# A change to a kernel

A Trainium2 kernel in raw Bass. Each change is traced through the code before it is run; then its result is given, and at the end why.

## The inputs

The reference program's inputs, by name, type and shape:

~~~text
x: float32 [8, 192, 64, 64]
L0_conv_w1: float32 [24, 192]
L0_conv_b1: float32 [24]
L0_conv_a1: float32 [1]
L0_conv_w2: float32 [24, 192]
L0_conv_b2: float32 [24]
L0_conv_a2: float32 [1]
L0_conv_wa: float32 [192, 192]
L0_conv_ba: float32 [192]
L0_conv_aa: float32 [1]
L1_conv_m0: float32 [192, 3, 1]
L1_conv_m1: float32 [192, 3, 3]
L1_conv_m2: float32 [192, 3, 3]
L1_conv_m3: float32 [192, 1, 3]
L1_conv_b0: float32 [192, 3, 1]
L1_conv_b1: float32 [192, 3, 1]
L1_conv_b2: float32 [192, 3, 1]
L1_conv_b3: float32 [192, 1, 1]
L1_conv_f0: float32 [192, 3, 1]
L1_conv_f1: float32 [192, 3, 1]
L1_conv_f2: float32 [192, 3, 1]
~~~

## The kernel

This version passes the check below. Parts that the changes do not touch are left out, as marked.

~~~python
from contextlib import ExitStack
import concourse.bass as bass
from concourse import mybir
ALU = mybir.AluOpType
ACT = mybir.ActivationFunctionType
F32 = mybir.dt.float32
F16 = mybir.dt.float16
AX_X = mybir.AxisListType.X
B, C, HW = 8, 192, 64 * 64
CR = C // 8
P = 128
HALF = C // 2
N = 512
BLOCKS = HW // N
NT = N // P
MT = HW // P
PAIRS = MT // 2
MAXES = NT * BLOCKS
SUB = 32
VW = C + 2
EPS = 1e-5
LN2 = 0.6931471805599453
ESHIFT = 14 * LN2
BIG = 4096.0
PER_STEP = 3
START = 1
QK = BLOCKS
VB = PAIRS
BANKS = QK + VB
PW = P + C
COL_A, COL_AA, COL_M, COL_X, COL_H = range(5)
NCOLS = 5
STACK_DMAS = 5
SIDES = 2 * 3
SIDE_DMAS = 2
NORM_DMAS, CONST_DMAS = 3, 6
UC = 16
UNITS = C // UC
PER_H = UNITS // 2
HID = 3
HC = 1024
HALVES = 2 * UNITS
SLOTS = 4 * UNITS
# ... lines 44 to 50 stand in the diff
TANH_AT, SIGN_AT, SIZE_AT, RESULT_AT = (2, 6), (3, 7), (5, 9), (12, 15)
SPLIT_AT = (2, 6)
TURN_AT = 7
FIRST_COUNTS = (0, 0, 4, 4, 4, 4, 4, 3, 3, 3, 3)
IN_X = 4
V_LEAD = 5
FIRST_TILE = 2
FIRST_AT = (VB - V_LEAD + 1) // 2
M0, M1, M2, M3 = 0, 3, 12, 21
M1C, M2C, M3C = 24, 27, 30
M0R, M1R, M2R = 31, 32, 35
NM = 38
F0O, F1O, F2O = 0, 1, 2
NF = 3
B0, B1, B2, B3, B0O, B1O, B2O = 0, 3, 6, 9, 10, 11, 12
NB = 13
SETUP_STEPS = 9 + 2
GN1_STEPS = 12
GN2_STEPS = 18
MAX_STEPS = 6
STAT_STEPS = 7
QUARTERS = 4
SUM_AT = {(j, p): (1 - j // 2, j % 2 * 2 + i) for j in range(4) for i, p in enumerate((8, 14))}
SQUARE_AT = {at: (n // QUARTERS, n % QUARTERS)
             for n, at in enumerate([(j, p) for j in (4, 5, 6) for p in ((4, 8, 14) if j < 6 else (4, 8))])}
def tile_uses():
    uses = []
    for w in range(HALVES + 1):
        if w < HALVES:
            uses += [("h1", 2 * w), ("h1", 2 * w + 1)]
        if w >= 1:
            uses.append(("h3", w - 1))
        if w < HALVES:
            uses += [("h2", 2 * w), ("h2", 2 * w + 1)]
    return uses
USES = tile_uses()
SPOT = {use: n for n, use in enumerate(USES)}
def tile(kind, i):
    return FIRST_TILE + 2 * (SPOT[kind, i] % 3)
def tile_user(kind, i):
    n = SPOT[kind, i]
    return USES[n - 3] if n >= 3 else None
def max_tiles(p, first):
    if first:
        return list(range(sum(FIRST_COUNTS[:p]), sum(FIRST_COUNTS[:p + 1])))
    return list(range(min(PER_STEP * p, MAXES), min(PER_STEP * (p + 1), MAXES)))
def folded(c):
    return FOLD[c // 2 % 2]
def unfolded_before(c):
    return sum(not folded(i) for i in range(c))
def tail_unit(i, last):
    return i if last else ORDER[i]
def tails_in(j, at):
    return {p: 2 * j + k for k, p in enumerate(at) if 2 * j + k < UNITS}
def bank_of(n):
    return n % 4 if n < QK else n % 2
def bank_user(n):
    return max(n - 3, 0) if n < QK + 2 else n - 1
def own_banks(g):
    return 4 + 2 * (g % 2)
def out_bank(j, h):
    return own_banks(j if j + 1 < BLOCKS else j + 1) + 1 - h
def program(nc, x, wall, cols, g6, sel, eye, diag, mraw, fraw, braw, x2d, out):
    x_rows = x.rearrange("b c h w -> (b c) (h w)")
    out_rows = out.rearrange("b c h w -> (b c) (h w)")
    with ExitStack() as ctx:
        def sb(name, shape, dt=F32):
            return ctx.enter_context(nc.sbuf_tensor(name, shape, dt))
        def sem(name):
            return ctx.enter_context(nc.semaphore(name))
        xp = sb("xp", [P, 2, HW])
        kst = sb("kst", [P, HW], F16)
        qst = sb("qst", [P, HW], F16)
        v_sb = sb("v_sb", [P, MT, VW + C], F16)
        w_raw = sb("w_raw", [HALF + 1, 2, PW])
        w_s = sb("w_s", [HALF + 1, 2, PW])
        cols_sb = sb("cols_sb", [P, NCOLS])
        omac = sb("omac", [P, NCOLS])
        g6_sb = sb("g6_sb", [HALF, HALF])
        sel_sb = sb("sel_sb", [HALF, P + PER_H])
# ... lines 131 to 211 left out
        ps = ctx.enter_context(nc.psum_tensor("ps", [P, 8, N], F32))
# ... lines 213 to 263 left out
        t2_ready = sem("t2_ready")
        h2_ready = sem("h2_ready")
# ... lines 266 to 276 left out
        def settle(eng):
            eng.wait_ge(consts_in, CONST_DMAS * 16)
# ... lines 279 to 284 left out
        def _(sp):
# ... lines 286 to 320 left out
            def load_res(l, row, i, last):
                freed = sp.compute_val(l * (UNITS // XR) * 16 + i // XR * 16 + START)
                settle(sp)
# ... lines 324 to 328 left out
            def phase_a(l, row, proj):
# ... lines 330 to 346 left out
                else:
# ... lines 348 to 355 left out
                    for v in range(HALVES):
                        if v >= 1:
                            done = sp.compute_val(l * SLOTS + 2 * v + 2)
                            settle(sp)
# ... lines 360 to 375 left out
            def phase_b(b, row, row_next, l):
# ... lines 377 to 383 left out
                for j in range(BLOCKS):
# ... lines 385 to 397 left out
                    if j == BLOCKS - 1:
                        if l is not None:
                            read = sp.compute_val(l * SLOTS + SLOTS)
                            settle(sp)
                            sp.wait_ge(t0_ready, read)
                        summed_up = sp.compute_val(b * 4 * QUARTERS + 4 * QUARTERS)
                        settle(sp)
# ... lines 405 to 425 left out
        def _(pool):
# ... lines 427 to 506 left out
            def signed(l, i, last):
                logit = logits_of(tail_unit(i, last), last)
                now = pool.compute_val(l * UNITS + i + 1)
                settle(pool)
# ... lines 511 to 513 left out
            def root1(i):
                if i is None:
                    pool.wait_ge(gn1_step, 6)
                else:
                    spread = pool.compute_val(i * GN1_STEPS + 6)
                    settle(pool)
                    pool.wait_ge(gn1_step, spread)
                pool.tensor_tensor(rstd[:, :], gvar[:, :], minus_half[:, :], ALU.pow).then_inc(gn1_std, 1)
            def root2(l):
                spread = pool.compute_val(l * GN2_STEPS + 6)
                settle(pool)
                pool.wait_ge(gn2_step, spread)
                pool.tensor_tensor(rsnm[:, :, 0], gvar2[:, :], minus_half[:, :], ALU.pow).then_inc(gn2_std, 1)
            def phase_a(l, proj):
                pj = counter(l)
                now = 0 if proj else UNITS
                def queries(n):
# ... lines 531 to 534 left out
                    settle(pool)
                    pool.wait_ge(val_ready, ready)
                    pool.tensor_copy(parts, p_val[:, n % 2, :]).then_inc(qk_hi, 1)
                def values(v):
                    vals = p_val[:, v % 2, 0:2 * C].rearrange("p (k n) -> p k n", k=2)
                    ready = pool.compute_val(pj(BANKS, QK + v + 1))
                    settle(pool)
# ... lines 542 to 573 left out
            def moments(b, which):
                n = [3 * which]
                def step(ins):
# ... lines 577 to 579 left out
                    settle(pool)
                    pool.wait_ge(stat_step, done)
                summed_up = pool.compute_val(b * 4 * QUARTERS + 2 * QUARTERS * (which + 1))
                settle(pool)
# ... lines 584 to 591 left out
            def split_high(b, j):
                normalised = pool.compute_val(b * BLOCKS + j + 1 + START)
                turned = pool.compute_val(b * 2 * BLOCKS + 2 * j + START)
                settle(pool)
# ... lines 596 to 598 left out
            def split_low(b, j):
                cast = pool.compute_val(b * (BLOCKS - 1) + j + 1)
                settle(pool)
# ... lines 602 to 604 left out
            def phase_b(b, l):
                for j in range(BLOCKS):
# ... lines 607 to 610 left out
                    for p in range(PAIRS):
# ... lines 612 to 614 left out
                        if adds or subtracts or multiplies or (j >= 1 and p in SPLIT_AT):
                            lowered = pool.compute_val(b * BLOCKS * PAIRS + j * PAIRS + p + 2)
                            settle(pool)
# ... lines 618 to 638 left out
        def _(act):
# ... lines 640 to 664 left out
            def phase_a(l, proj):
# ... lines 666 to 673 left out
                def first_tanh(w, half=None):
# ... lines 675 to 678 left out
                    if w >= T0R:
                        act.wait_ge(h1_mm, l * SLOTS + 2 * (w - T0R) + 2)
# ... lines 681 to 690 left out
                def tanh(kind, c, dst, layer, before, after):
                    u, d, at = c // 4, c // 2 % 2, tile(kind, c)
                    act.wait_ge(before, l * SLOTS + c + 1)
# ... lines 694 to 720 left out
                for w in range(HALVES + (0 if proj else 3)):
# ... lines 722 to 730 left out
                    if w < HALVES:
                        for c in (2 * w, 2 * w + 1):
                            if c >= HR2:
                                act.wait_ge(h3_mm, l * HALVES + w)
                            tanh("h2", c, th2[:, c % HR2, :, :], 2, h2_mm, t2_ready)
# ... lines 736 to 748 left out
            def phase_b(b, l):
                aside = x4[0:HALF, 0, HC:2 * HC]
                quarter = HW // QUARTERS
                def sum_up(h, i):
                    if i == 0:
                        loaded = act.compute_val(b * 16 + 32)
                        settle(act)
# ... lines 756 to 758 left out
                def square_up(h, i):
                    if (h, i) == (0, 0):
                        known = act.compute_val(b * STAT_STEPS + 3)
                        settle(act)
# ... lines 763 to 791 left out
        def _(dve):
# ... lines 793 to 953 left out
            def phase_a(l, proj):
# ... lines 955 to 979 left out
                def gate(kind, c, t, col, before, after):
                    at = tile(kind, c)
                    dve.wait_ge(before, l * SLOTS + c + 1)
# ... lines 983 to 1007 left out
                settle(dve)
# ... lines 1009 to 1026 left out
                for w in range(HALVES + (0 if proj else 3)):
# ... lines 1028 to 1041 left out
                    if w < HALVES:
                        for c in (2 * w, 2 * w + 1):
                            if not folded(c):
                                gate("h2", c, th2[:, c % HR2, :, :], F2O, t2_ready, h2_ready)
# ... lines 1046 to 1053 left out
            def phase_b(b, l):
# ... lines 1055 to 1058 left out
                for j in range(BLOCKS):
# ... lines 1060 to 1065 left out
                    for p in range(PAIRS):
# ... lines 1067 to 1083 left out
                        if last and p == 2:
                            known = dve.compute_val(b * STAT_STEPS + STAT_STEPS)
                            settle(dve)
# ... lines 1087 to 1099 left out
        def _(pe):
# ... lines 1101 to 1110 left out
            def shifts(i):
                if i is None:
                    pe.wait_ge(gn1_step, GN1_STEPS)
                else:
                    scaled = pe.compute_val(i * GN1_STEPS + GN1_STEPS)
                    settle(pe)
# ... lines 1117 to 1149 left out
            def second_done(l, c):
                if folded(c):
                    return t2_ready, pe.compute_val(l * SLOTS + c + 1)
                return h2_ready, pe.compute_val(l * UNFOLDED + unfolded_before(c) + 1)
            def tile_free(l, kind, i):
# ... lines 1155 to 1157 left out
                if user[0] == "h1":
                    return h1_ready, pe.compute_val(l * SLOTS + user[1] + 1)
                if user[0] == "h2":
                    return second_done(l, user[1])
                return lu_ready, pe.compute_val(l * HALVES + user[1] + 1)
            def third_layer(l, w):
                u, at = w // 2, tile("h3", w)
                mixed, gated = second_done(l, 2 * w + 1)
                reader, read = tile_free(l, "h3", w)
                settle(pe)
                pe.wait_ge(mixed, gated)
                if tile_user("h3", w)[0] != "h2":
                    pe.wait_ge(reader, read)
# ... lines 1171 to 1180 left out
            def phase_a(l, proj):
# ... lines 1182 to 1209 left out
                def first_layer(s):
# ... lines 1211 to 1215 left out
                    tanh_done = pe.compute_val(l * SLOTS + s + 1)
                    reader, read = tile_free(l, "h1", s)
                    settle(pe)
                    pe.wait_ge(t0_ready, tanh_done)
                    pe.wait_ge(reader, read)
# ... lines 1221 to 1223 left out
                                            t0[64 * a:64 * a + 64, w % T0R, half, k * N:(k + 1) * N],
                                            start=True, stop=True)
                    ins.then_inc(h1_mm, 1)
                def second_layer(c):
                    u, at = c // 4, tile("h2", c)
                    gated = pe.compute_val(l * SLOTS + c + 1)
                    reader, read = tile_free(l, "h2", c)
                    settle(pe)
                    pe.wait_ge(h1_ready, gated)
                    if tile_user("h2", c) is None or tile_user("h2", c)[0] != "h1":
                        pe.wait_ge(reader, read)
                    for a in range(2):
                        for k in range(2):
                            ins = pe.matmul(ps[64 * a:64 * a + 64, at + k, :], w2[64 * k:64 * k + 64, u, :],
                                            th1[64 * k:64 * k + 64, c % HR1, a, :], start=True, stop=True)
                    ins.then_inc(h2_mm, 1)
                def first_two(g):
                    if g == 0:
                        for i in range(2):
                            pe.wait_ge(stacks_in[i], STACK_DMAS * 16)
                    if g >= 3:
                        pe.wait_ge(max_red, 2 * g - 4)
                    for m in (2 * g, 2 * g + 1):
                        pe.matmul(ps[:, 2 + 2 * (g % 3) + m % 2, :], qst[:, m // BLOCKS * P:(m // BLOCKS + 1) * P],
                                  kst[:, (m % BLOCKS) * N:(m % BLOCKS + 1) * N], start=True, stop=True
                                  ).then_inc(max_mm, 1)
                if l is None:
                    for n in range(QK):
                        qk_bank(n)
                    for v in range(VB):
                        value_bank(v)
                        if v >= VB // 2:
                            first_two(v - VB // 2)
                    for g in range(VB // 2, MAXES // 2):
                        first_two(g)
                    turn_max(0, 0)
                    pe.wait_ge(max_in, 16)
                    scores(0, 0)
                    scores(0, 1)
                    return
                pe.wait_ge(out_norm, l * BLOCKS + BLOCKS + START)
                pe.wait_ge(x2_ready, l * 2 * BLOCKS + 2 * BLOCKS - 2 + START)
                for h in range(2):
                    turn_out(BLOCKS - 1, h)
                if proj:
                    qk_bank(1)
                averages2(l, 0)
                averages2(l, 1)
                if proj:
                    qk_bank(2)
                pe.wait_ge(gn2_step, l * GN2_STEPS + 12)
                pe.matmul(ps[:, 6, 0:4 * PER_H], sel_sb[:, 0:P], own.rearrange("p q k -> p (q k)"), start=True,
                          stop=True).then_inc(gn2_mm, 1)
                if proj:
                    for n in range(3, QK):
                        qk_bank(n)
                if proj:
                    for v in range(V_LEAD):
                        value_bank(v)
                pe.wait_ge(set_gp, 3)
                def side_work(w, i):
                    v, m = V_LEAD + 2 * w + i, 2 * (w - FIRST_AT) + i
                    if proj and v < VB:
                        value_bank(v)
                    if proj and 0 <= m < MAXES:
                        first_max(m)
                    if proj and m == MAXES + 1:
                        turn_max(pj(BLOCKS, 0), 0)
                for w in range(HALVES + (0 if proj else 1)):
                    if w < HALVES:
                        first_layer(2 * w)
                        side_work(w, 0)
                        first_layer(2 * w + 1)
                    if w >= 1:
                        third_layer(l, w - 1)
                    if w < HALVES:
                        if proj and w == HALVES - 1:
                            pe.wait_ge(max_in, pj(BLOCKS * 16, 16))
                            scores(0, 0)
                        second_layer(2 * w)
                        side_work(w, 1)
                        second_layer(2 * w + 1)
                if proj:
                    pe.wait_ge(t2_ready, l * SLOTS + SLOTS - 1)
                    scores(0, 1)
            def phase_b(b, l):
                def max_tile(base, q_col, m, bank, evacuated):
                    if m >= 2:
                        pe.wait_ge(max_red, base + (m - 1))
                    elif evacuated is not None:
                        pe.wait_ge(out_norm, evacuated + START)
                    pe.matmul(ps[:, bank + m % 2, :], qst[:, q_col + m // BLOCKS * P:q_col + (m // BLOCKS + 1) * P],
                              kst[:, (m % BLOCKS) * N:(m % BLOCKS + 1) * N], start=True, stop=True
                              ).then_inc(max_mm, 1)
                for j in range(BLOCKS):
                    first, last = j == 0, j + 1 == BLOCKS
                    pairs = pe.compute_val(b * BLOCKS * PAIRS + j * PAIRS)
                    maxes = pe.compute_val(b * BLOCKS * MAXES + j * MAXES + MAXES)
                    blocks = pe.compute_val(b * BLOCKS + j)
                    q_col, q_next = j * N, j * N + N
                    mine, free = own_banks(j), own_banks(j + 1)
                    for p in range(PAIRS):
                        if p + 2 < PAIRS or not last:
                            pe.wait_ge(lo_ready, pairs + (p + 1))
                            if p + 2 == PAIRS:
                                pe.wait_ge(max_in, blocks * 16 + 32)
                            scores(q_col if p + 2 < PAIRS else q_next, p + 2)
                        else:
                            pe.wait_ge(lo_ready, pairs + (p + 1))
                        if p == 0 and first:
                            pe.wait_ge(v_done, b * VB + VB)
                            if l is not None:
                                pe.wait_ge(t2_ready, l * SLOTS + SLOTS)
                        if p == 0 and not first:
                            pe.wait_ge(x2_ready, b * 2 * BLOCKS + 2 * (j - 1) + START)
                        if last and p == 3:
                            pe.wait_ge(out_norm, blocks + START)
                            averages1(b + 1, 0)
                        if last and p == 5:
                            averages1(b + 1, 1)
                        if last and p == 9:
                            shifts(b + 1)
                        if last and p == 12:
                            pe.wait_ge(ws_ready, b + 2)
                        if first and l is not None:
                            if p == 1:
                                third_layer(l, HALVES - 1)
                            if p == 2:
                                pe.wait_ge(lu_ready, l * HALVES + HALVES)
                        todo = max_tiles(p, first) if not last else []
                        spots = (1, 3, 5, 7) if len(todo) == 4 else (5, 6, 7) if p == 0 else (2, 5, 7)
                        for i in range(2):
                            m = 2 * p + i
                            for t in range(NT):
                                eh = e_hi[:, p % 4, i * N + t * P:i * N + (t + 1) * P]
                                el = e_lo[:, p % 4, i * N + t * P:i * N + (t + 1) * P]
                                acc = ps[:, mine + t // 2, (t % 2) * 256:(t % 2) * 256 + C + 1]
                                pe.matmul(acc, eh, v_sb[:, m, 0:C + 1], start=(m == 0 and t % 2 == 0), stop=False,
                                          skip_group_check=True)
                                pe.matmul(acc[:, 0:C], eh, v_sb[:, m, VW:VW + C], start=False, stop=False,
                                          skip_group_check=True)
                                ins = pe.matmul(acc, el, v_sb[:, m, 0:C + 1], start=False, stop=(m == MT - 1),
                                                skip_group_check=True)
                                if i == 1 and t == NT - 1:
                                    ins.then_inc(summed, 1)
                                if p == 12 and not last and i * NT + t == TURN_AT:
                                    turn_max(blocks + 1, free)
                                if i * NT + t in spots and todo:
                                    max_tile(maxes, q_next, todo.pop(0), free, None if first else blocks)
                        if not first and p in (12, 13):
                            if p == 12:
                                pe.wait_ge(out_split, b * (BLOCKS - 1) + j)
                            elif not last:
                                pe.wait_ge(max_rows, blocks + 2)
                            turn_parts(j - 1, p - 12)
                project(0)
            for k in range(2):
                averages1(0, k)
            shifts(None)
            phase_a(None, True)
            phase_b(0, None)
            with pe.Fori(0, B - 1) as l:
                phase_a(l, True)
                phase_b(pe.compute_val(l + 1), l)
            phase_a(B - 1, False)
def layout(inputs):
    import numpy as np
    a = {k: np.asarray(v) for k, v in inputs.items()}
    f = np.float32
    wall = np.zeros((HALF + 1, 2, PW), f)
    cols = np.zeros((P, NCOLS), f)
    for k, which in enumerate((2, 2, 1, 1)):
        wall[0:HALF, :, k * SUB:k * SUB + CR] = a[f"L0_conv_w{which}"].T.reshape(2, HALF, CR).transpose(1, 0, 2)
        wall[HALF, 1, k * SUB:k * SUB + CR] = a[f"L0_conv_b{which}"]
        cols[k * SUB:(k + 1) * SUB, COL_A] = a[f"L0_conv_a{which}"]
    wall[HALF, 1, CR:CR + 3] = (BIG, 1.0, 1.0)
    wall[0:HALF, :, P:] = a["L0_conv_wa"].T.reshape(2, HALF, C).transpose(1, 0, 2)
    wall[HALF, 1, P:] = a["L0_conv_ba"]
    cols[:, COL_AA] = a["L0_conv_aa"]
    cols[SUB:2 * SUB, COL_M] = cols[3 * SUB:, COL_M] = -1.0
    is_x = np.arange(P) % 64 >= HID * UC
    cols[:, COL_X], cols[:, COL_H] = is_x, ~is_x
    per = C // 32
    g6 = np.kron(np.eye(HALF // per, dtype=f), np.full((per, per), 1.0 / per, f))
    sel = np.zeros((HALF, P + PER_H), f)
    for q in range(PER_H):
        sel[q * UC + np.arange(P) % UC, np.arange(P)] = 1.0
        sel[q * UC:(q + 1) * UC, P + q] = 1.0
    diag = np.zeros((P, 4, UC), f)
    diag[np.arange(P), :, np.arange(P) % UC] = 1.0
    diag[is_x, 1:, :] = 0.0
    diag[64:, 2, :] = diag[:64, 3, :] = 0.0
    def rows(of):
        parts = [of(min(j, HID - 1)).reshape(UNITS, UC, -1).transpose(1, 0, 2) for j in range(4)]
        return np.ascontiguousarray(np.concatenate(parts * 2, 0))
    m0, m1, m2, m3 = (a[f"L1_conv_m{i}"] for i in range(4))
# ... lines 1420 to 1440 left out
~~~

## The check

Each version is built for the chip and then run in the instruction-level simulator with its race detector on. The run must end, and the outputs must be finite and agree with the reference within bounds. A version can fail by a data race, a semaphore race, a deadlock, NaN or inf, wrong values, a read of memory that it has not written, or a refusal by the build. The simulator fills memory that was never written with NaN and refuses most reads of bytes that still belong to an earlier tile.

## Change 1, to the kernel above

~~~diff
--- before.py
+++ after.py
@@ -44,7 +44,7 @@
 CHUNKS = 4
 X4R, T0R, HR1, HR2, XR, LUR = 2, 3, 4, 2, 4, 6
 X4_DMAS = SIDES * (UNITS // X4R + 1)
-FOLD = (True, True)
+FOLD = (True, False)
 UNFOLDED = 2 * UNITS * FOLD.count(False)
 ORDER = [6, 7, 8, 9, 10, 11, 0, 1, 2, 3, 4, 5]
 SUMS_AT, DIFFERENCE_AT, SIGNED_AT = (1, 5), (3, 7), (4, 8)
~~~

### Trace

1. The diff has one hunk, `FOLD = (True, True)` to `(True, False)`. It changes `folded(c)`, `UNFOLDED`, `unfolded_before` and `second_done`. It also makes DVE run `gate("h2", ...)`, touching `th2`, the h2 tiles in PSUM, `t2_ready` and `h2_ready`. No buffer, shape or pool size changes.

2. Constants: UNITS = 192/16 = 12, HALVES = 24, SLOTS = 48. `folded(c)` reads `FOLD[c // 2 % 2]`, so c = 0, 1 are folded, 2, 3 unfolded, and so on to 46, 47 (23 % 2 = 1), which are unfolded. UNFOLDED becomes 2*12*1 = 24, and 24 of the 48 values of c are unfolded, so the count per `l` agrees. Before the change it was 0 and `if not folded(c)` never let DVE gate h2.

3. Do the `h2_ready` targets match? `l * UNFOLDED + unfolded_before(c) + 1` gives 1 for c = 2, 2 for c = 3, 24 for c = 47. DVE gates the unfolded c in ascending order, passing `h2_ready` as `after`. The increment line is left out; one per gate agrees with the targets.

4. Tile ring. For w >= 1, iteration w starts at use 5w-1: h1 2w, h1 2w+1, h3 w-1, h2 2w, h2 2w+1. For h1 2w+1 the user three back is h2 2(w-1); at w = 2 this is h2 2, so `tile_free` returns `h2_ready` 24l+1. PE waits for the DVE gate there, in `pe.wait_ge(reader, read)`. The h1 2w tile follows an h3 and uses `lu_ready`; the h2 tiles follow h1 tiles, covered by `h1_ready`.

5. Does `third_layer` skip a needed wait? For h3 w-1 at use 5w+1 the user is use 5w-2, h2 2(w-1)+1, the same c that `second_done(l, 2 * w + 1)` in `third_layer` waits on. The skip is sound for both folds. The last, h3 23 at use 119, follows h3 22 and waits for `lu_ready`.

6. Could the new waits deadlock? At w = 2 PE waits for DVE's gate of c = 2, which waits for `t2_ready` from ACT, which needs `h2_mm` from iteration 1. All of that is earlier in the printed loops. No cycle shows.

7. `th2` has HR2 = 2 slots. For `c >= HR2` ACT rewrites a slot after `act.wait_ge(h3_mm, l * HALVES + w)`, and PE reaches that h3 only after the gate, so DVE's new access to `th2` is finished too.

8. What follows the last h2 tiles? Uses 117, 118, 119 are h2 46, h2 47, h3 23. Tiles: 117 % 3 = 0 gives banks 2, 3; 118 % 3 = 1 gives 4, 5; 119 % 3 = 2 gives 6, 7. After the loop PE does `pe.wait_ge(t2_ready, l * SLOTS + SLOTS - 1)` then `scores(0, 1)`. The target 48l+47 is met when ACT has finished its tanh of c = 46. That was the last reader while c = 46 was folded.

9. Now `gate` for c = 46 takes `at = tile(kind, c)`, hence banks 2, 3, and starts only after `dve.wait_ge(before, l * SLOTS + c + 1)`, which is `t2_ready` 48l+47. This is the very value that releases PE. The gate's operand lines are left out, but `at` names its PSUM tile. The body of `scores` is also left out; with attention sums in 4 to 7, pair 1 fits banks 2, 3, and this wait has no other visible purpose.

10. Does an earlier wait order them? PE's preceding `second_layer(47)` waits for `h1_ready` 48(l+1), the gate of h1 47, which does not show that h2 46 has been gated. No `h2_ready` wait stands before `scores(0, 1)`; the first for c = 47 is in `third_layer(l, HALVES - 1)` at p == 1 of phase_b.

11. The same pattern recurs at p == 0: `pe.wait_ge(t2_ready, l * SLOTS + SLOTS)` precedes sums into `own_banks(0)` = 4, 5, the tile of h2 47, also unfolded. Its gate is released by the same value. `lo_ready` might order this one if DVE raises it after its gates; those lines are left out.

12. The Trainium skill's PSUM page says that TensorE writing and VectorE reading one bank and quadrant at once is a collision, which the hardware does not arbitrate. Overwritten scores could also give wrong values, but the race detector objects to the unordered pair first.

13. Forecast: ring and counts adapt through `second_done`, while the two hand-written `t2_ready` waits at the phase boundary still assume ACT is the last reader. A data race in PSUM between PE's scores (or first sums) and DVE's gates is expected, ahead of wrong values.

Verdict before the run: it fails with a data race (chance of passing: 7 in 100).

### Result

The version failed with a data race.

~~~text
PsumBankConflict: PSUM bank conflict (core 0): PE WRITE(ps) and the earlier DVE READ(ps) both use PSUM bank 2, partitions 0-31, and nothing orders them: the earlier instruction is DVE instruction #734 and engine PE is only synchronized with DVE instructions through #732.
Prior Instruction I-7071 : DVE TensorScalarPtr wait:S[t2_ready]>=R[DVE_tmp_7058] out=[dt.float32@th2_set:[[2048, 128], [1, 1024]]] in=[dt.float32@th2_set:[[2048, 128], [1, 1024]], dt.float32@gates_set+35:[[36, 128], [1, 1]], dt.float32@ps_set+1024:[[4096, 128], [1, 1024]]] op0=AluOpType.mult reverse0=False op1=AluOpType.add reverse1=False apply_transpose=False is_tensor_scalar_addr=False is_scalar_tensor_tensor=True is_tensor_tensor_scan=False negate_second_output=False  update:S[h2_ready]++1
Current Instruction I-14897 :  PE Matmult wait:S[t2_ready]>=R[PE_tmp_14849] out=[dt.float32@ps_set+1024:[[4096, 128], [1, 512]]] in=[dt.float16@qst_set:[[4096, 128], [1, 512]], dt.float16@kst_set+256:[[4096, 128], [1, 128]]] start_tensor_calc=True stop_tensor_calc=True tile_size=(128, 128) tile_position=(0, 0) 
~~~

## Trying a fix

Steps 9 and 10 found it: I-14897, likely the first matmul of `scores(0, 1)`, writes bank 2 on `t2_ready` alone, which also releases DVE's gate I-7071 (#734). PE must wait for `h2_ready`; step 11's wait at `p == 0` has the same slip.

~~~diff
--- before.py
+++ after.py
@@ -1305,5 +1305,5 @@
                         second_layer(2 * w + 1)
                 if proj:
-                    pe.wait_ge(t2_ready, l * SLOTS + SLOTS - 1)
+                    pe.wait_ge(h2_ready, l * UNFOLDED + UNFOLDED - 1)
                     scores(0, 1)
             def phase_b(b, l):
@@ -1334,5 +1334,5 @@
                             pe.wait_ge(v_done, b * VB + VB)
                             if l is not None:
-                                pe.wait_ge(t2_ready, l * SLOTS + SLOTS)
+                                pe.wait_ge(h2_ready, l * UNFOLDED + UNFOLDED)
                         if p == 0 and not first:
                             pe.wait_ge(x2_ready, b * 2 * BLOCKS + 2 * (j - 1) + START)
~~~

The counts 24l+23 and 24l+24 are the gates of c = 46 and c = 47. Each gate itself waits for ACT's tanh, so both readers of each tile precede PE's next write. Neither gate needs later PE work in the printed code, so no deadlock is expected. The remaining risk is a left-out line, such as another use of `t2_ready` or an ACT access to `th2`, that still assumes every c is folded. Chance of passing: 88 in 100.

The patched version passed the check.

The run confirms that the two waits together pass; neither hunk was run alone, so the one at `p == 0` is not proven needed, and the patched version was not run on a chip. The patch cures the fault and keeps DVE's h2 gates. It gives up following `FOLD`: with `(True, True)` or `(False, True)` its two counts would not cover c = 46 and c = 47, as `second_done` would. No other printed place needs mending.

## Why change 1 failed

The deciding rule is that the write which reuses a tile must be ordered after the completion of every reader on another engine, by a wait on that reader's own count or through other waits. It follows from the code and the message.

With both folds True no DVE gate read h2, and ACT's count was enough.

A chip would be exposed too: the Trainium skill's PSUM page says a TensorE write and VectorE read of one bank and quadrant at once is a collision that the hardware does not arbitrate.

The trace in hindsight. The forecast was right. Steps 8 and 9 decided it, and the message confirms the pair, bank 2 and the shared `t2_ready` wait.

One side detail is false. Step 4 says, for w >= 1, "The h1 2w tile follows an h3". At w = 1, h1 2 is use 4 and its user three back is use 1, h1 1, so the wait is for `h1_ready`; the claim holds from w = 2.

Step 3 assumed the left-out increment, and step 9 the gate's operands and the banks of `scores`. The message prints `update:S[h2_ready]++1`, the gate's operands and a PE write to bank 2; it does not print bank 3 for `scores`.

Step 10's "No `h2_ready` wait stands before `scores(0, 1)`" is too broad as worded. By step 4 the loop has `h2_ready` waits, the last of them for c = 43 in `third_layer(l, 21)`; none of them covers c = 46 or 47, which is what the argument needs.

Step 12's "Overwritten scores" has the direction wrong. In the message the gate writes `th2` and only reads `ps`, so what the race could spoil is the h2 tile of c = 46, overwritten by the scores before the gate has read it.

Step 11's race at `p == 0` stays open in the failing version: the run stopped before it, and the `lo_ready` producer is left out. The patched version waits for c = 47 there.

To carry over. When a change gives a buffer a new last reader, check every place that reuses the buffer, including those after the loop. A reuse by another engine must be ordered after that reader completes, by its own semaphore or through a chain of other waits; a count that also releases the reader does not do this.
